# A change to a kernel

A Trainium2 kernel in raw Bass. Each change is traced through the code before it is run; then its result is given, and at the end why.

## The inputs

From the reference program:

~~~python
kernel_name = 'mk_decoder_preln_d1_seqx_r4_2f26c4'
~~~

The reference program's inputs, by name, type and shape:

~~~text
x: float32 [1, 2048, 256]
ctx_1024: float32 [1, 1601, 256]
L0_attn_W_qkv: float32 [256, 768]
L0_attn_b_qkv: float32 [768]
L0_attn_ln_w: float32 [256]
L0_attn_ln_b: float32 [256]
L0_xattn_Wq: float32 [256, 256]
L0_xattn_bq: float32 [256]
L0_xattn_Wk: float32 [256, 256]
L0_xattn_bk: float32 [256]
L0_xattn_Wv: float32 [256, 256]
L0_xattn_bv: float32 [256]
L0_xattn_Wo: float32 [256, 256]
L0_xattn_bo: float32 [256]
L0_ffn_Wq: float32 [256, 256]
L0_ffn_bq: float32 [256]
L0_ffn_Wk: float32 [256, 256]
L0_ffn_bk: float32 [256]
L0_ffn_Wv: float32 [256, 256]
L0_ffn_bv: float32 [256]
L0_ffn_Wo: float32 [256, 256]
L0_ffn_bo: float32 [256]
L0_ffn_router_w: float32 [256, 1]
L0_ffn_router_b: float32 [1]
L0_ffn_W1: float32 [4, 256, 1024]
L0_ffn_b1: float32 [4, 1024]
L0_ffn_W2: float32 [4, 1024, 256]
L0_ffn_b2: float32 [4, 256]
L0_ffn_ln1_g: float32 [256]
L0_ffn_ln1_b: float32 [256]
L0_ffn_ln2_g: float32 [256]
L0_ffn_ln2_b: float32 [256]
~~~

## The kernel

This version passes the check below. Parts that the changes do not touch are left out, as marked.

~~~python
import concourse.bass as bass
from concourse import mybir
from contextlib import ExitStack
def decoder_layer_kernel(nc, io, out):
    fp32, fp16, i32 = mybir.dt.float32, mybir.dt.float16, mybir.dt.int32
    ALU = mybir.AluOpType
    ACT = mybir.ActivationFunctionType
    AX = mybir.AxisListType
    P = 128
    T, C = io["x"].shape[1:]
    S_CTX = io["ctx_1024"].shape[1]
    NT = T // P
    KC = C // P
    GRP = 4
    NG = NT // GRP
    QG = GRP * P
# ... lines 17 to 19 left out
    H, D = 16, C // 16
    SLOT = 64
    MROW = 3 * D
    NCT = -(-S_CTX // P)
    CTX_LAST = S_CTX - (NCT - 1) * P
    ctx = ExitStack()
    with ctx:
# ... lines 27 to 30 left out
        x_sb = sb("x_sb", [P, NT, C])
        src_sb = sb("src_sb", [P, NT, C])
        k_op = sb("k_op", [P, H // 2, T], fp16)
        v_aug = sb("v_aug", [P, NT, H, 2 * D])
        q_arena = sb("q_arena", [P, NT * H * SLOT // 2])
        attn_tok = sb("attn_tok", [P, NT, C])
        p_arena = sb("p_arena", [P, 4 * 1024])
        w_xq = sb("w_xq", [P, KC, C])
        w_xkv = sb("w_xkv", [P, KC, 2 * C])
        w_xo = sb("w_xo", [P, KC, C])
        w_fqkv = sb("w_fqkv", [P, KC, 3 * C])
        w_fo = sb("w_fo", [P, KC, C])
        ROWS = ["xattn_bq", "xattn_bk", "xattn_bv", "xattn_bo", "ffn_bq", "ffn_bk", "ffn_bv", "ffn_bo",
                "ffn_router_w", "ffn_ln1_g", "ffn_ln1_b", "ffn_ln2_g", "ffn_ln2_b"]
        rows = sb("rows", [P, len(ROWS), C])
        def row(name, n=1):
            i = ROWS.index(name)
            return rows[:, i:i + n, :].rearrange("p n c -> p (n c)")
        ident = sb("ident", [P, P])
        ident16 = sb("ident16", [P, P], fp16)
        band_mask = sb("band_mask", [P, 2 * P])
        stat6 = sb("stat6", [P, 4, 6])
# ... lines 53 to 55 left out
        E, F = io["L0_ffn_W1"].shape[0], io["L0_ffn_W1"].shape[2]
# ... lines 57 to 60 left out
        def carve(arena, at, *shape):
            n = 1
            for k in shape:
                n *= k
            v = arena[:, at:at + n]
            if len(shape) == 2:
                v = v.rearrange("p (a b) -> p a b", b=shape[1])
            if len(shape) == 3:
                v = v.rearrange("p (a b c) -> p a b c", b=shape[1], c=shape[2])
            return v
        q_op = q_arena[:, :].bitcast(fp16).rearrange("p (a t) -> p a t", a=H // 2)
        q_tok = sb("q_tok", [P, 2, H, SLOT], fp16)
# ... lines 73 to 80 left out
        xin = carve(p_arena, 0, 2, C)
        xT = carve(p_arena, 512, 2, KC, P)
        s_pair = [ctx.enter_context(nc.psum_tensor(f"s_pair{i}", [P, 1024], fp32)) for i in range(2)]
        singles = [ctx.enter_context(nc.psum_tensor(f"bank{i}", [P, 512], fp32)) for i in range(4, 8)]
        def bank(i):
            return s_pair[i // 2][:, (i % 2) * 512:(i % 2 + 1) * 512] if i < 4 else singles[i - 4][:, :]
# ... lines 87 to 92 left out
        def ticks(eng, n, depth, tick, head=GRP, unroll=GRP):
            loops = (n - head) // unroll
            for t in range(head):
                tick(t, t % unroll)
            with eng.Fori(head // unroll, head // unroll + loops) as g:
                for r in range(unroll):
                    tick(g * unroll + r, r)
            for t in range(head + loops * unroll, n + depth):
                tick(t, t % unroll)
        def tile_at(t, stage, n):
            if isinstance(t, int) and not 0 <= t - stage < n:
                return None
            return t - stage
        def some(t, least=1):
            return not isinstance(t, int) or t >= least
        block = ctx.enter_context(nc.Block())
        def norm_aggr(dve, ring, steps):
            dve.bn_aggr(mean_var[:, ring, :], stat6[:, ring, :]).then_inc(steps, 1)
        def norm_root(act, ring, steps, count, roots):
            act.wait_ge(steps, count + 2)
            act.activation(rstd[:, ring:ring + 1], mean_var[:, ring, 1:2], ACT.Sqrt, bias=eps_col[:, :]).then_inc(roots, 1)
        def norm_apply(dve, i, ring, source, dest, steps, count, roots):
            dve.wait_ge(roots, i + 1)
            dve.reciprocal(rstd[:, ring:ring + 1], rstd[:, ring:ring + 1]).then_inc(steps, 1)
            dve.wait_ge(steps, count + 3)
            dve.tensor_scalar(dest, source, mean_var[:, ring, 0:1], rstd[:, ring:ring + 1],
                              ALU.subtract, ALU.mult).then_inc(steps, 1)
        def band_tensor(pe):
# ... lines 121 to 123 left out
            def tick(t, r):
# ... lines 125 to 164 left out
        def band_scalar(act):
            act.wait_ge(s["const"], 1)
            def tick(t, r):
                if (i := tile_at(t, 3, NT)) is not None:
                    norm_root(act, 2 + (r - 3) % 2, s["band_out"], 5 * i, s["band_root"])
                if (i := tile_at(t, 0, NT)) is not None:
                    norm_root(act, r % 2, s["band_ln"], 4 * i, s["band_ln_root"])
                    act.wait_ge(s["band_xT_ps"], i + 1)
                    if some(i - 1):
                        act.wait_ge(s["band_qkv_ps"], i - 1)
                    act.activation(xT[:, r % 2, :, :], bank(r % 2)[:, 0:C].rearrange("p (k t) -> p k t", k=KC),
                                   ACT.Copy).then_inc(s["band_xT"], 1)
            ticks(act, NT, 3, tick)
        def band_vector(dve):
# ... lines 179 to 181 left out
            def tick(t, r):
# ... lines 183 to 227 left out
        def band_gpsimd(pool):
            pool.wait_ge(s["ld_band"], 16 * 5)
            def tick(t, r):
                if (i := tile_at(t, 1, NT)) is not None:
                    pool.wait_ge(s["band_ln"], 4 * i + 4)
                    pool.tensor_tensor(x_sb[:, i, :], x_sb[:, i, :], band_rows[:, 2, :], ALU.add).then_inc(s["band_xb"], 1)
            ticks(pool, NT, 1, tick)
        def weights_tensor(pe):
# ... lines 236 to 238 left out
            for w in range(4):
                for k in range(KC):
                    for o in range(KC):
                        last = pe.transpose(bank(w)[:, k * C + o * P:k * C + (o + 1) * P],
                                            w_xraw[:, w, o, k * P:(k + 1) * P], ident[:, :])
                last.then_inc(s["xw_ps"], 1)
        def weights_scalar(act):
            for w, dest in enumerate((w_xq[:, :, :], w_xkv[:, :, 0:C], w_xkv[:, :, C:2 * C], w_xo[:, :, :])):
# ... lines 247 to 461 stand in the diff
        nm_T = sb("nm_T", [P, 2, GRP, 32], fp16)
        o_sb = sb("o_sb", [P, QG])
        rden = sb("rden", [P, GRP * 4])
# ... lines 465 to 472 stand in the diff
                self.starts = [min(i * self.width, keys - self.width) for i in range(4)]
                self.s = {n: ctx.enter_context(nc.semaphore(f"{name}_{n}")) for n in (
                    "m_ready", "m_free", "nm", "nm_T", "q_max", "score", "exp", "pv", "o_sb", "recip")}
                self.item_slot, self.result_slot, at = {n: n for n in range(ITEMS + LEAD)}, {}, ITEMS + LEAD
# ... lines 477 to 489 left out
            def items_at(self, b, kt):
                parts = self.parts_at(b, kt)
# ... lines 492 to 497 left out
            def heads_at(self, b, kt):
                halves = [self.item(p // 2)[0] % 2 for p in self.parts_at(b, kt)][:4]
                if sorted(halves) != [0, 0, 1, 1]:
                    halves = [1, 1, 0, 0]
                free = {0: [0, 2], 1: [1, 3]}
                return tuple(free[1 - h].pop(0) for h in halves)
        def attention_tensor(pe, at):
            z = at.s
            def maximum(n, part):
                b, (a, c, qt), slot = n // ITEMS, at.item(n), at.item_slot[n]
                if part == 0 and slot >= 2:
                    pe.wait_ge(z["m_free"], slot - 1)
                rows, pair, at_q = slice(SLOT * (a % 2), SLOT * (a % 2) + MROW), b % 4 * 2 + a // 2, b // 4 * QG + qt * P
                k0 = at.starts[2 * c + part]
                last = pe.matmul(m_tile[slot % 2][:, part * 512:part * 512 + at.width], q_op[rows, pair, at_q:at_q + P],
                                 k_op[rows, pair, k0:k0 + at.width], start=True, stop=True, tile_position=(SLOT * (a % 2), 0))
                if part == 1:
                    last.then_inc(z["m_ready"], 1)
            def score(b, kt, i):
# ... lines 517 to 521 left out
                rows, pair = slice(SLOT * (a % 2), SLOT * (a % 2) + MROW + 1), b % 4 * 2 + a // 2
                pe.matmul(score_bank[k % 3][0:m, :], k_op[rows, pair, kt * P:kt * P + m], q_op[rows, pair, b // 4 * QG:(b // 4 + 1) * QG],
                          start=True, stop=True, tile_position=(SLOT * (a % 2), 0)).then_inc(z["score"], 1)
            def sums(unit, half):
                b, kt = unit // at.n, unit % at.n
                m, low, width = at.tiles[kt][1], half * QG // at.halves, QG // at.halves
# ... lines 528 to 530 left out
                for i, a in enumerate(at.heads_at(b, kt)):
                    last = pe.matmul(o_bank[32 * a:32 * a + 32, low:low + width], v_aug[0:m, kt, b % 4 * 4 + a, :],
                                     at.prob(4 * unit + i)[0:m, low:low + width], start=kt == 0 and half == 0, stop=kt == at.n - 1 and half == at.halves - 1,
                                     tile_position=(0, 32 * a))
                last.then_inc(z["pv"], 1)
            def turn_sums(b):
                slot = at.result_slot[b]
                pe.wait_ge(z["m_free"], slot - 1)
                pe.wait_ge(z["o_sb"], b + 1)
# ... lines 540 to 547 stand in the diff
                    for i in range(4):
                        score(b, kt, i)
                        if i < len(parts):
                            maximum(parts[i] // 2, parts[i] % 2)
                        if i == 1 and at.halves == 2 and unit >= 1:
# ... lines 553 to 582 left out
        def attention_vector(dve, at):
            z = at.s
            def maximum(n):
                b, (a, c, qt), slot = n // ITEMS, at.item(n), at.item_slot[n]
                dve.wait_ge(z["m_ready"], slot + 1)
                dve.tensor_reduce(nm_part[:, b % 2, qt, a, c:c + 1],
                                  m_tile[slot % 2][:, :].rearrange("p (h k) -> p h k", h=2)[:, :, 0:at.width],
                                  AX.XY, ALU.max, negate=True).then_inc(z["m_free"], 1)
                if n % ITEMS == ITEMS - 1:
                    dve.wait_ge(z["m_free"], slot + 1)
                    dve.tensor_reduce(nm[:, b % 2, :, 0:4], nm_part[:, b % 2, :, :, :], AX.X, ALU.min).then_inc(z["nm"], 1)
                    dve.wait_ge(z["nm"], b + 1)
                    if b >= 2:
                        dve.wait_ge(z["q_max"], 16 * 16 * (b - 1))
                    dve.transpose(nm_T[:, b % 2, :, :].rearrange("p q r -> p (q r)"),
                                  nm[:, b % 2, :, :].rearrange("p q r -> p (q r)")).then_inc(z["nm_T"], 1)
# ... lines 599 to 619 left out
        def attention_sync(sp, at):
            z = at.s
            for b in range(BLOCKS):
                sp.wait_ge(z["nm_T"], b + 1)
                for a in range(4):
                    for qt in range(GRP):
# ... lines 626 to 636 stand in the diff
            def tick(t, r):
                if (i := tile_at(t, 0, NT)) is not None:
                    if some(i - 1):
                        pool.wait_ge(post["post_aT_ps"], i - 1)
                    pool.tensor_copy(at_in[:, r % 2, :], attn_tok[:, i, :]).then_inc(post["post_at"], 1)
                if (i := tile_at(t, 3, NT)) is not None:
                    pool.wait_ge(post["post_norm"], i + 1)
                    if some(i - 1):
                        pool.wait_ge(post["post_key"], i - 1)
                    pool.tensor_tensor(product[:, (r - 3) % 2, :], src_sb[:, i, :], row("ffn_router_w"), ALU.mult).then_inc(post["post_product"], 1)
            ticks(pool, NT, 3, tick, HEAD, 2)
        def post_tensor(pe):
            z = post
            def tick(t, r):
# ... lines 651 to 665 left out
        def post_scalar(act):
            z = post
            def tick(t, r):
# ... lines 669 to 683 left out
        def post_vector(dve):
            z = post
            def tick(t, r):
# ... lines 687 to 741 left out
        place = small(E, NT)
        counts, full, first = small(E), small(E, NT), small(E)
        tiles_of, place_f = small(E), small(NT)
        after, slot_f = small(NS, E), small(NS)
        slot_expert = small(NS).bitcast(i32)
        dest, place_in, place_tile = (small(NT).bitcast(i32) for _ in range(3))
# ... lines 748 to 761 left out
        def moe_sync(sp):
# ... lines 763 to 766 left out
            sp.dma_start(w2_sb.rearrange("p (e c n) -> p e c n", e=E, c=FC),
                         io["L0_ffn_W2"].rearrange("e (c p) n -> p e c n", p=P)).then_inc(z["moe_weights"], 16)
            sp.dma_start(b2_rows, io["L0_ffn_b2"].rearrange("e n -> (e n)").partition_broadcast(P)).then_inc(z["moe_weights"], 16)
            for g in range(NG):
                sp.wait_ge(post["post_norm"], GRP * (g + 1))
                sp.dma_start(by_tile(x_rows)[:, GRP * g:GRP * (g + 1), :], src_sb[:, GRP * g:GRP * (g + 1), :]).then_inc(z["moe_rows_stored"], 16)
            sp.wait_ge(z["moe_stored0"], 16 * (NS - NS // 2))
            sp.wait_ge(z["moe_stored1"], 16 * (NS // 2))
        def moe_constants(pool):
# ... lines 776 to 778 left out
            pool.memset(before_token, 1.0).then_inc(z["moe_consts"], 1)
            pool.memset(ones, 1.0).then_inc(z["moe_consts"], 1)
# ... lines 781 to 787 stand in the diff
            z = moe
            pool.wait_ge(z["moe_rows_stored"], 16 * (1 + NG))
# ... lines 790 to 809 left out
        def moe_tensor(pe):
# ... lines 811 to 824 left out
            def tick(t, r):
# ... lines 826 to 854 left out
        def moe_scalar(act):
# ... lines 856 to 859 left out
            def tick(t, r):
                if (i := tile_at(t, 1, NS)) is not None:
                    e = act.value_load(slot_expert[0:1, bass.ds(i, 1)], min_val=0, max_val=E - 1)
                if (i := tile_at(t, 2, NS)) is not None:
                    q = (r - 2) % 2
                    act.wait_ge(z["moe_b1"], i + 1)
                    for c in range(FC):
                        if c % 4 == 0:
                            act.wait_ge(z["moe_h_ps"], FC * i + c + 4)
                        act.activation(hidden[:, q, c, :], bank(2 * q + c // 4)[:, (c % 4) * P:(c % 4 + 1) * P], ACT.Relu,
                                       bias=b1_use[:, c:c + 1]).then_inc(z["moe_relu"], 1)
# ... lines 871 to 882 left out
        def moe_vector(dve):
# ... lines 884 to 960 left out
            def tick(t, r):
# ... lines 962 to 997 left out
        def _(sp):
# ... lines 999 to 1004 left out
            sp.dma_start(band_rows[:, 2, :], io["L0_attn_ln_b"].partition_broadcast(P)).then_inc(s["ld_band"], 16)
            sp.dma_start(x_sb[:, GRP:NT, :], x_view[:, GRP:NT, :]).then_inc(s["ld_x"], 16)
            for w, n in enumerate(("Wq", "Wk", "Wv", "Wo")):
                sp.dma_start(w_xraw[:, w, :, :], io["L0_xattn_" + n].rearrange("(o p) i -> p o i", p=P)).then_inc(s["ld_xw"], 16)
            for n in ROWS:
                v = io["L0_" + n]
                v = v.rearrange("c o -> (c o)") if len(v.shape) == 2 else v
                sp.dma_start(row(n), v.partition_broadcast(P)).then_inc(s["ld_rows"], 16)
            sp.dma_start(b1_col[:, :, :], io["L0_ffn_b1"].rearrange("e (c p) -> p e c", p=P),
                         allow_slow_non_contiguous=True).then_inc(s["ld_small"], 16)
            sp.dma_start(router_bias[:, :], io["L0_ffn_router_b"].partition_broadcast(P)).then_inc(s["ld_small"], 16)
            for w, n in enumerate(("Wq", "Wk", "Wv")):
# ... lines 1017 to 1023 stand in the diff
            moe_sync(sp)
        @block.gpsimd
        def _(pool):
            pool.memset(eps_col[:, :], EPS).then_inc(s["const"], 1)
            pool.memset(ident[:, :], 0.0).then_inc(s["const_zero"], 1)
            pool.memset(ident16[:, :], 0.0).then_inc(s["const_zero"], 1)
# ... lines 1030 to 1039 left out
            pool.memset(v_aug[:, :, :, D:2 * D], 0.0).then_inc(s["v_const"], 1)
            pool.wait_ge(s["v_const"], 1)
            pool.memset(v_aug[:, :, :, D:D + 1], 1.0).then_inc(s["v_const"], 1)
            for q in range(2):
                pool.memset(k_tok[:, q, :, MROW:SLOT], 0.0).then_inc(s["k_const"], 1)
            pool.wait_ge(s["k_const"], 2)
            for q in range(2):
                pool.memset(k_tok[:, q, :, MROW:MROW + 1], 1.0).then_inc(s["k_const"], 1)
# ... lines 1048 to 1060 stand in the diff
        @block.tensor
        def _(pe):
            band_tensor(pe)
            weights_tensor(pe)
            pe.wait_ge(s["band_st"], NT)
            pe.wait_ge(s["band_out"], 5 * NT)
# ... lines 1067 to 1083 stand in the diff
            moe_tensor(pe)
        @block.scalar
# ... lines 1086 to 1095 stand in the diff
        @block.vector
        def _(dve):
# ... lines 1098 to 1107 stand in the diff
_NAMES = ["x", "ctx_1024"] + ["L0_attn_" + n for n in ("W_qkv", "b_qkv", "ln_w", "ln_b")] + \
    ["L0_xattn_" + n for n in ("Wq", "bq", "Wk", "bk", "Wv", "bv", "Wo", "bo")] + \
    ["L0_ffn_" + n for n in ("Wq", "bq", "Wk", "bk", "Wv", "bv", "Wo", "bo", "router_w", "router_b",
                             "W1", "b1", "W2", "b2", "ln1_g", "ln1_b", "ln2_g", "ln2_b")]
def kernel(**inputs):
# ... lines 1113 to 1117 left out
    arrays, io = {}, {}
    for name in _NAMES:
        a = _np.ascontiguousarray(inputs[name])
        arrays[f"in_{name}"] = a
        io[name] = nc.dram_tensor(f"in_{name}", a.shape, _mybir.dt.from_np(a.dtype), kind="ExternalInput").ap()
# ... lines 1123 to 1127 left out
~~~

## The check

Each version is built for the chip and then run in the instruction-level simulator with its race detector on. The run must end, and the outputs must be finite and agree with the reference within bounds. A version can fail by a data race, a semaphore race, a deadlock, NaN or inf, wrong values, a read of memory that it has not written, or a refusal by the build. The simulator fills memory that was never written with NaN and refuses most reads of bytes that still belong to an earlier tile.

## Change 1, to the kernel above

~~~diff
--- before.py
+++ after.py
@@ -247,215 +247,291 @@
                 act.wait_ge(s["xw_ps"], w + 1)
                 act.activation(dest, bank(w).rearrange("p (k n) -> p k n", k=KC), ACT.Copy).then_inc(s["xw"], 1)
         HEAD = 6
+        ITEMS = 32
+        LEAD = 12
         qk32 = carve(p_arena, 1024, 2, 2 * C)
         k_tok = carve(p_arena, 2048, 2, H * SLOT // 2)
         k_tok = k_tok.rearrange("p a b -> p (a b)").bitcast(fp16).rearrange("p (a h s) -> p a h s", h=H, s=SLOT)
-        at_in = carve(p_arena, 3072, 2, C)
+        beside_in = carve(p_arena, 3072, 2, C)
         aT = carve(p_arena, 3584, 2, KC, P)
+        def half(i, r):
+            return i // 2 if isinstance(i, int) else (i - r % 2) // 2
+        def turned_rows(arena):
+            return arena[:, :, :].rearrange("p i (k t) -> p i k t", k=KC)
+        def by_head(v):
+            return v.rearrange("p (h d) -> p h d", h=H)
         class Stage:
-            def __init__(self, name, tiles, weights, width, bias, has_q, has_kv, front=None, loaded=None, beside=False):
-                self.name, self.tiles, self.weights, self.width = name, tiles, weights, width
-                self.bias, self.has_q, self.has_kv, self.front, self.loaded = bias, has_q, has_kv, front, loaded
+            def __init__(self, name, tiles, kept_T, k=None, q=None, front=None, loaded=None, beside=False):
+                self.name, self.tiles, self.k, self.q, self.front, self.loaded = name, tiles, k, q, front, loaded
                 self.f = 1 if front else 0
-                self.s = {n: ctx.enter_context(nc.semaphore(f"{name}_{n}")) for n in (
-                    "in0", "in1", "ln", "root", "xT_ps", "xT", "proj", "sum", "v", "hi", "split", "copy", "kT", "kop", "qT", "qop",
-                    "at", "aT_ps", "aT", "o_ps", "kept", "res", "res_bias")}
-                self.xin, self.xT = (at_in, aT) if beside else (xin, xT)
-                self.qk = qk32[:, :, C:2 * C] if beside else qk32
-                self.xT_bank, self.proj_banks = (0, (1, 5)) if beside else (2, (3, 4))
-            def rows(self, t):
-                return CTX_LAST if self.loaded and isinstance(t, int) and t == NCT - 1 else P
+                self.kept_T = turned_rows(kept_T)
+                names = ["xT_ps", "xT"] + (["in0", "in1"] if loaded else ["ln", "root"])
+                names += ["aT_ps", "aT", "o_ps", "kept", "res", "res_bias"] if front else []
+                names += ["k_proj", "k_sum", "k_hi", "k_lo", "k_dup", "kT", "kop"] if k else []
+                names += ["q_proj", "q_sum", "q_hi", "q_lo", "q_dup", "qT", "qop"] if q else []
+                self.s = {n: ctx.enter_context(nc.semaphore(f"{name}_{n}")) for n in names}
+                self.xin, self.xT_bank, self.q_bank = (beside_in, 0, 1) if beside else (xin, 2, 5)
+            def rows(self, i):
+                return CTX_LAST if self.loaded and i == NCT - 1 else P
+            def tile(self, t, stage):
+                return t - stage if 0 <= t - stage < self.tiles else None
+            def q_tile(self, t, stage):
+                return t - stage if self.q and 0 <= t - stage < GRP else None
         def stage_tensor(pe, st):
-            z, f, n = st.s, st.f, st.tiles
-            def tick(t, r):
-                if (i := tile_at(t, f + 2, n)) is not None:
-                    q, m = (r - f - 2) % 2, st.rows(i)
+            z, f = st.s, st.f
+            def tick(t):
+                if st.k and (i := st.tile(t, f + 2)) is not None:
                     pe.wait_ge(z["xT"], i + 1)
-                    if some(i - 1):
-                        pe.wait_ge(z["split"], i - 1)
-                    for at in range(0, st.width, 512):
-                        w = min(512, st.width - at)
-                        dest = bank(st.proj_banks[q] if at == 0 else 5)[0:m, 0:w]
-                        if at and some(i):
-                            pe.wait_ge(z["v"], i)
-                        for k in range(KC):
-                            last = pe.matmul(dest, st.xT[:, q, k, 0:m], st.weights[:, k, at:at + w],
-                                             start=k == 0, stop=k == KC - 1)
-                    last.then_inc(z["proj"], 1)
-                if (i := tile_at(t, f + 1, n)) is not None:
-                    q, m = (r - f - 1) % 2, st.rows(i)
+                    if i >= 2:
+                        pe.wait_ge(z["k_sum"], i - 1)
+                    m = st.rows(i)
+                    for k in range(KC):
+                        last = pe.matmul(bank(3 + i % 2)[0:m, 0:C], st.kept_T[:, i, k, 0:m], st.k[0][:, k, :], start=k == 0, stop=k == KC - 1)
+                    last.then_inc(z["k_proj"], 1)
+                if (i := st.q_tile(t, f + 2)) is not None:
+                    pe.wait_ge(z["xT"], i + 1)
+                    if i:
+                        pe.wait_ge(z["q_sum"], i)
+                    for k in range(KC):
+                        last = pe.matmul(bank(st.q_bank)[:, 0:C], st.kept_T[:, i, k, :], st.q[0][:, k, :], start=k == 0, stop=k == KC - 1)
+                    last.then_inc(z["q_proj"], 1)
+                if (i := st.tile(t, f + 1)) is not None:
+                    m = st.rows(i)
                     if st.loaded:
-                        pe.wait_ge(z[f"in{q}"], 16 * half(i, r - f - 1) + 16)
+                        pe.wait_ge(z[f"in{i % 2}"], 16 * (i // 2) + 16)
                     else:
                         pe.wait_ge(z["ln"], 4 * i + 4)
-                    if some(i):
+                    if i:
                         pe.wait_ge(z["xT"], i)
                     for k in range(KC):
-                        last = pe.transpose(bank(st.xT_bank)[:, k * P:k * P + m], st.xin[0:m, q, k * P:(k + 1) * P], ident[0:m, 0:m])
+                        last = pe.transpose(bank(st.xT_bank)[:, k * P:k * P + m], st.xin[0:m, i % 2, k * P:(k + 1) * P], ident[0:m, 0:m])
                     last.then_inc(z["xT_ps"], 1)
-                if st.front and (i := tile_at(t, 1, n)) is not None:
+                if st.front and (i := st.tile(t, 1)) is not None:
                     pe.wait_ge(z["aT"], i + 1)
-                    if some(i):
+                    if i:
                         pe.wait_ge(z["res"], i)
                     for k in range(KC):
-                        last = pe.matmul(bank(1)[:, 0:C], aT[:, (r - 1) % 2, k, :], st.front[:, k, :],
-                                         start=k == 0, stop=k == KC - 1)
+                        last = pe.matmul(bank(1)[:, 0:C], aT[:, i % 2, k, :], st.front[:, k, :], start=k == 0, stop=k == KC - 1)
                     last.then_inc(z["o_ps"], 1)
-                if st.front and (i := tile_at(t, 0, n)) is not None:
-                    pe.wait_ge(z["at"], i + 1)
-                    if some(i):
+                if st.front and (i := st.tile(t, 0)) is not None:
+                    if i:
                         pe.wait_ge(z["aT"], i)
                     for k in range(KC):
-                        last = pe.transpose(bank(0)[:, k * P:(k + 1) * P], at_in[:, r % 2, k * P:(k + 1) * P], ident[:, :])
+                        last = pe.transpose(bank(0)[:, k * P:(k + 1) * P], attn_tok[:, i, k * P:(k + 1) * P], ident[:, :])
                     last.then_inc(z["aT_ps"], 1)
-                if st.has_kv and (i := tile_at(t, f + 3, n)) is not None:
-                    q, m = (r - f - 3) % 2, st.rows(i)
-                    pe.wait_ge(z["split"], i + 1)
-                    pe.wait_ge(z["copy"], i + 1)
-                    if some(i):
+                if st.k and (i := st.tile(t, f + 3)) is not None:
+                    m = st.rows(i)
+                    pe.wait_ge(z["k_lo"], i + 1)
+                    pe.wait_ge(z["k_dup"], i + 1)
+                    if i:
                         pe.wait_ge(z["kop"], i)
                     for pair in range(H // 2):
                         last = pe.transpose(bank(6).bitcast(fp16)[:, pair * P:pair * P + m],
-                                            k_tok[0:m, q, 2 * pair:2 * pair + 2, :].rearrange("p h s -> p (h s)"),
+                                            k_tok[0:m, i % 2, 2 * pair:2 * pair + 2, :].rearrange("p h s -> p (h s)"),
                                             ident16[0:m, 0:m])
                     last.then_inc(z["kT"], 1)
-                if st.has_q and (i := tile_at(t, f + 3, n)) is not None:
-                    q = (r - f - 3) % 2
-                    pe.wait_ge(z["split"], i + 1)
-                    pe.wait_ge(z["copy"], i + 1)
-                    if some(i):
+                if (i := st.q_tile(t, f + 3)) is not None:
+                    pe.wait_ge(z["q_lo"], i + 1)
+                    pe.wait_ge(z["q_dup"], i + 1)
+                    if i:
                         pe.wait_ge(z["qop"], i)
                     for pair in range(H // 2):
                         last = pe.transpose(bank(7).bitcast(fp16)[:, pair * P:(pair + 1) * P],
-                                            q_tok[:, q, 2 * pair:2 * pair + 2, :].rearrange("p h s -> p (h s)"), ident16[:, :])
+                                            q_tok[:, i % 2, 2 * pair:2 * pair + 2, :].rearrange("p h s -> p (h s)"), ident16[:, :])
                     last.then_inc(z["qT"], 1)
             return tick
         def stage_scalar(act, st):
-            z, f, n = st.s, st.f, st.tiles
-            def tick(t, r):
-                if (i := tile_at(t, f + 1, n)) is not None:
-                    q, m = (r - f - 1) % 2, st.rows(i)
+            z, f = st.s, st.f
+            def tick(t):
+                if (i := st.tile(t, f + 1)) is not None:
+                    m = st.rows(i)
                     act.wait_ge(z["xT_ps"], i + 1)
-                    if some(i - 1):
-                        act.wait_ge(z["proj"], i - 1)
-                    act.activation(st.xT[:, q, :, 0:m], bank(st.xT_bank)[:, 0:C].rearrange("p (k t) -> p k t", k=KC)[:, :, 0:m],
+                    act.activation(st.kept_T[:, i, :, 0:m], bank(st.xT_bank)[:, 0:C].rearrange("p (k t) -> p k t", k=KC)[:, :, 0:m],
                                    ACT.Copy).then_inc(z["xT"], 1)
-                if st.front and (i := tile_at(t, 0, n)) is not None:
+                if st.front and (i := st.tile(t, 0)) is not None:
                     act.wait_ge(z["aT_ps"], i + 1)
-                    if some(i - 1):
+                    if i >= 2:
                         act.wait_ge(z["o_ps"], i - 1)
-                    act.activation(aT[:, r % 2, :, :], bank(0)[:, 0:C].rearrange("p (k t) -> p k t", k=KC),
+                    act.activation(aT[:, i % 2, :, :], bank(0)[:, 0:C].rearrange("p (k t) -> p k t", k=KC),
                                    ACT.Copy).then_inc(z["aT"], 1)
-                if (i := tile_at(t, f + 2, n)) is not None:
-                    q, m = (r - f - 2) % 2, st.rows(i)
-                    act.wait_ge(z["hi"], i + 1)
-                    if st.has_q:
-                        last = act.activation(q_tok[0:m, q, :, D:2 * D], q_tok[0:m, q, :, 0:D], ACT.Copy)
-                    if st.has_kv:
-                        last = act.activation(k_tok[0:m, q, :, 2 * D:3 * D], k_tok[0:m, q, :, 0:D], ACT.Copy)
-                    last.then_inc(z["copy"], 1)
-                if not st.loaded and (i := tile_at(t, f, n)) is not None:
-                    norm_root(act, (r - f) % 2, z["ln"], 4 * i, z["root"])
-                if st.has_kv and (i := tile_at(t, f + 3, n)) is not None:
+                if st.k and (i := st.tile(t, f + 2)) is not None:
+                    m = st.rows(i)
+                    act.wait_ge(z["k_hi"], i + 1)
+                    act.activation(k_tok[0:m, i % 2, :, 2 * D:3 * D], k_tok[0:m, i % 2, :, 0:D], ACT.Copy).then_inc(z["k_dup"], 1)
+                if (i := st.q_tile(t, f + 2)) is not None:
+                    act.wait_ge(z["q_hi"], i + 1)
+                    act.activation(q_tok[:, i % 2, :, D:2 * D], q_tok[:, i % 2, :, 0:D], ACT.Copy).then_inc(z["q_dup"], 1)
+                if not st.loaded and (i := st.tile(t, f)) is not None:
+                    norm_root(act, i % 2, z["ln"], 4 * i, z["root"])
+                if st.k and (i := st.tile(t, f + 3)) is not None:
                     m = st.rows(i)
                     act.wait_ge(z["kT"], i + 1)
-                    act.activation(k_op[:, :, bass.ds(i * P, m)],
-                                   bank(6).bitcast(fp16).rearrange("p (h t) -> p h t", t=P)[:, :, 0:m],
+                    act.activation(k_op[:, :, i * P:i * P + m], bank(6).bitcast(fp16).rearrange("p (h t) -> p h t", t=P)[:, :, 0:m],
                                    ACT.Copy).then_inc(z["kop"], 1)
-                if st.has_q and (i := tile_at(t, f + 3, n)) is not None:
+                if (i := st.q_tile(t, f + 3)) is not None:
                     act.wait_ge(z["qT"], i + 1)
-                    act.activation(q_op[:, :, bass.ds(i * P, P)],
-                                   bank(7).bitcast(fp16).rearrange("p (h t) -> p h t", t=P),
+                    act.activation(q_op[:, :, i * P:(i + 1) * P], bank(7).bitcast(fp16).rearrange("p (h t) -> p h t", t=P),
                                    ACT.Copy).then_inc(z["qop"], 1)
             return tick
         def stage_vector(dve, st):
-            z, f, n = st.s, st.f, st.tiles
-            ck = C if st.has_q else 0
-            first = C * (st.has_q + st.has_kv)
-            def tick(t, r):
-                i, b = tile_at(t, f + 2, n), None if st.loaded else tile_at(t, f, n)
+            z, f = st.s, st.f
+            def tick(t):
+                i, qi, b = st.tile(t, f + 2) if st.k else None, st.q_tile(t, f + 2), None if st.loaded else st.tile(t, f)
                 if i is not None:
-                    q, m = (r - f - 2) % 2, st.rows(i)
-                    dve.wait_ge(z["proj"], i + 1)
-                    dve.tensor_tensor(st.qk[0:m, q, 0:first], bank(st.proj_banks[q])[0:m, 0:first], row(st.bias, first // C)[0:m, :],
-                                      ALU.add).then_inc(z["sum"], 1)
+                    m, k32 = st.rows(i), qk32[:, i % 2, C:2 * C]
+                    dve.wait_ge(z["k_proj"], i + 1)
+                    dve.tensor_tensor(k32[0:m, :], bank(3 + i % 2)[0:m, 0:C], row(st.k[1])[0:m, :], ALU.add).then_inc(z["k_sum"], 1)
+                if qi is not None:
+                    q32 = qk32[:, qi % 2, 0:C]
+                    dve.wait_ge(z["q_proj"], qi + 1)
+                    dve.tensor_tensor(q32, bank(st.q_bank)[:, 0:C], row(st.q[1]), ALU.add).then_inc(z["q_sum"], 1)
                 if st.front and b is not None:
                     dve.wait_ge(z["o_ps"], b + 1)
                     dve.wait_ge(z["res_bias"], b + 1)
                     dve.tensor_tensor(x_sb[:, b, :], bank(1)[:, 0:C], x_sb[:, b, :], ALU.add).then_inc(z["res"], 1)
                     dve.wait_ge(z["res"], b + 1)
-                if i is not None and st.has_kv:
-                    v_ps = bank(5)[0:m, 0:C] if first == 2 * C else bank(st.proj_banks[q])[0:m, C:2 * C]
-                    dve.tensor_tensor(v_aug[0:m, i, :, 0:D], v_ps.rearrange("p (h d) -> p h d", h=H),
-                                      row(st.bias, 3)[0:m, first:first + C].rearrange("p (h d) -> p h d", h=H)
-                                      if st.has_q else row(st.bias, 2)[0:m, C:2 * C].rearrange("p (h d) -> p h d", h=H),
-                                      ALU.add).then_inc(z["v"], 1)
+                if i is not None:
+                    dve.wait_ge(z["k_sum"], i + 1)
+                    if i >= 2:
+                        dve.wait_ge(z["kT"], i - 1)
+                    dve.tensor_copy(k_tok[0:m, i % 2, :, 0:D], by_head(k32[0:m, :])).then_inc(z["k_hi"], 1)
+                if qi is not None:
+                    dve.wait_ge(z["q_sum"], qi + 1)
+                    if qi >= 2:
+                        dve.wait_ge(z["qT"], qi - 1)
+                    dve.tensor_copy(q_tok[:, qi % 2, :, 0:D], by_head(q32)).then_inc(z["q_hi"], 1)
                 if b is not None:
-                    dve.bn_stats(stat6[:, (r - f) % 2, :], x_sb[:, b, :]).then_inc(z["ln"], 1)
+                    dve.bn_stats(stat6[:, b % 2, :], x_sb[:, b, :]).then_inc(z["ln"], 1)
+                if i is not None:
+                    dve.wait_ge(z["k_hi"], i + 1)
+                    dve.tensor_tensor(k_tok[0:m, i % 2, :, D:2 * D], by_head(k32[0:m, :]), k_tok[0:m, i % 2, :, 0:D], ALU.subtract).then_inc(z["k_lo"], 1)
+                if qi is not None:
+                    dve.wait_ge(z["q_hi"], qi + 1)
+                    dve.tensor_tensor(q_tok[:, qi % 2, :, 2 * D:3 * D], by_head(q32), q_tok[:, qi % 2, :, 0:D], ALU.subtract).then_inc(z["q_lo"], 1)
+                if b is not None:
                     dve.wait_ge(z["ln"], 4 * b + 1)
-                if i is not None:
-                    dve.wait_ge(z["sum"], i + 1)
-                    parts = []
-                    if st.has_q:
-                        if some(i - 1):
-                            dve.wait_ge(z["qT"], i - 1)
-                        parts.append((q_tok[0:m, q, :, :], 2 * D, st.qk[0:m, q, 0:C].rearrange("p (h d) -> p h d", h=H)))
-                    if st.has_kv:
-                        if some(i - 1):
-                            dve.wait_ge(z["kT"], i - 1)
-                        parts.append((k_tok[0:m, q, :, :], D, st.qk[0:m, q, ck:ck + C].rearrange("p (h d) -> p h d", h=H)))
-                    for op, _, full in parts:
-                        last = dve.tensor_copy(op[:, :, 0:D], full)
-                    last.then_inc(z["hi"], 1)
-                    dve.wait_ge(z["hi"], i + 1)
-                    for op, lo, full in parts:
-                        last = dve.tensor_tensor(op[:, :, lo:lo + D], full, op[:, :, 0:D], ALU.subtract)
-                    last.then_inc(z["split"], 1)
-                if not st.loaded and (i := tile_at(t, f, n)) is not None:
-                    norm_aggr(dve, (r - f) % 2, z["ln"])
-                    if some(i - 1):
-                        dve.wait_ge(z["xT_ps"], i - 1)
+                    norm_aggr(dve, b % 2, z["ln"])
+                    if b >= 2:
+                        dve.wait_ge(z["xT_ps"], b - 1)
                         if st.front:
-                            dve.wait_ge(z["kept"], i - 1)
-                    norm_apply(dve, i, (r - f) % 2, x_sb[:, i, :], st.xin[:, (r - f) % 2, :], z["ln"], 4 * i, z["root"])
+                            dve.wait_ge(z["kept"], b - 1)
+                    norm_apply(dve, b, b % 2, x_sb[:, b, :], st.xin[:, b % 2, :], z["ln"], 4 * b, z["root"])
             return tick
         def stage_gpsimd(pool, st):
-            z, f, n = st.s, st.f, st.tiles
-            def tick(t, r):
-                if st.front and (i := tile_at(t, 0, n)) is not None:
-                    if some(i - 1):
-                        pool.wait_ge(z["aT_ps"], i - 1)
+            z = st.s
+            def tick(t):
+                if (i := st.tile(t, 0)) is not None:
                     pool.tensor_tensor(x_sb[:, i, :], x_sb[:, i, :], row("xattn_bo"), ALU.add).then_inc(z["res_bias"], 1)
-                    pool.tensor_copy(at_in[:, r % 2, :], attn_tok[:, i, :]).then_inc(z["at"], 1)
-                if st.front and (i := tile_at(t, f + 1, n)) is not None:
+                if (i := st.tile(t, 2)) is not None:
                     pool.wait_ge(z["ln"], 4 * i + 4)
-                    pool.tensor_tensor(src_sb[:, i, :], st.xin[:, (r - f - 1) % 2, :], row("ffn_bo"), ALU.add).then_inc(z["kept"], 1)
-            ticks(pool, n, f + 3, tick, HEAD, 2)
-        def half(i, r):
-            return i // 2 if isinstance(i, int) else (i - r % 2) // 2
+                    pool.tensor_tensor(src_sb[:, i, :], st.xin[:, i % 2, :], row("ffn_bo"), ALU.add).then_inc(z["kept"], 1)
+            return tick
         def stage_sync(sp, st):
-            z, n = st.s, st.tiles
-            def tick(t, r):
-                m = st.rows(t)
-                if some(t - 1):
-                    sp.wait_ge(z["xT_ps"], t - 1)
-                sp.dma_start(xin[0:m, r % 2, :], st.loaded[bass.ds(t * P, m), :]).then_inc(z[f"in{r % 2}"], 16)
-            ticks(sp, n, 0, tick, HEAD, 2)
-        ctx_kv = Stage("ctx", NCT, w_xkv, 2 * C, "xattn_bk", has_q=False, has_kv=True, loaded=io["ctx_1024"][0])
-        cross_q = Stage("xq", NT, w_xq, C, "xattn_bq", has_q=True, has_kv=False, beside=True)
-        self_qkv = Stage("self", NT, w_fqkv, 3 * C, "ffn_bq", has_q=True, has_kv=True, front=w_xo)
-        def run_stage(eng, tick_of, st):
-            ticks(eng, st.tiles, st.f + 3, tick_of(eng, st), HEAD, 2)
-        def run_beside(eng, tick_of, a, b):
-            tick_a, tick_b = tick_of(eng, a), tick_of(eng, b)
-            def tick(t, r):
-                tick_a(t, r)
-                tick_b(t, r)
-            ticks(eng, a.tiles, b.tiles - a.tiles + 3, tick, HEAD, 2)
+            z = st.s
+            for i in range(st.tiles):
+                m = st.rows(i)
+                if i >= 2:
+                    sp.wait_ge(z["xT_ps"], i - 1)
+                sp.dma_start(xin[0:m, i % 2, :], st.loaded[i * P:i * P + m, :]).then_inc(z[f"in{i % 2}"], 16)
+        def run_stages(eng, tick_of, *stages):
+            run = [(st, tick_of(eng, st)) for st in stages]
+            for t in range(max(st.tiles + st.f + 3 for st in stages)):
+                for st, tick in run:
+                    tick(t)
+        ctx_k = Stage("ctx", NCT, attn_tok, k=(w_xkv[:, :, 0:C], "xattn_bk"), loaded=io["ctx_1024"][0])
+        cross_q = Stage("xq", NT, src_sb, q=(w_xq[:, :, :], "xattn_bq"), beside=True)
+        self_qk = Stage("self", NT, attn_tok, k=(w_fqkv[:, :, C:2 * C], "ffn_bk"), q=(w_fqkv[:, :, 0:C], "ffn_bq"), front=w_xo)
+        class Late:
+            QUERIES = NT - GRP
+            def __init__(self, name, keys, keys_T, v, queries, q):
+                self.keys, self.keys_T, self.v, self.queries, self.q = keys, turned_rows(keys_T), v, queries, q
+                self.queries_T = queries.kept_T
+                self.s = {n: ctx.enter_context(nc.semaphore(f"{name}_late_{n}")) for n in (
+                    "v_ps", "v", "v_bias", "q_ps", "q32", "q_sum", "q_hi", "q_lo", "q_dup", "qT", "qop")}
+                self.tiles = -(-keys // P)
+            def rows(self, i):
+                return min(P, self.keys - i * P)
+            def query_at(self, n):
+                return n // 3 if n % 3 == 0 and n // 3 < self.QUERIES else None
+            def value_at(self, n):
+                i = n // 3 if n % 3 == 1 and n // 3 < self.QUERIES + 2 else n // 3 + 2 if n % 3 == 0 and n // 3 >= self.QUERIES else None
+                return i if i is not None and i < self.tiles else None
+            def turn_at(self, n):
+                return n // 3 - 1 if n % 3 == 2 and 0 < n // 3 <= self.QUERIES else None
+            def dup_at(self, n):
+                return n // 3 if n % 3 == 2 and n // 3 < self.QUERIES else None
+        v_bank, q32_bank, turn_bank = bank(4), bank(5), bank(6)
+        q32_ring = carve(p_arena, 1024, 2, C)
+        def late_tensor(pe, lt, n):
+            z = lt.s
+            if (j := lt.query_at(n)) is not None:
+                if j:
+                    pe.wait_ge(z["q32"], j)
+                for k in range(KC):
+                    last = pe.matmul(q32_bank[:, 0:C], lt.queries_T[:, GRP + j, k, :], lt.q[0][:, k, :], start=k == 0, stop=k == KC - 1)
+                last.then_inc(z["q_ps"], 1)
+            if (i := lt.value_at(n)) is not None:
+                m = lt.rows(i)
+                if i:
+                    pe.wait_ge(z["v"], i)
+                for k in range(KC):
+                    last = pe.matmul(v_bank[0:m, 0:C], lt.keys_T[:, i, k, 0:m], lt.v[0][:, k, :], start=k == 0, stop=k == KC - 1)
+                last.then_inc(z["v_ps"], 1)
+            if (j := lt.turn_at(n)) is not None:
+                pe.wait_ge(z["q_lo"], j + 1)
+                pe.wait_ge(z["q_dup"], j + 1)
+                if j:
+                    pe.wait_ge(z["qop"], j)
+                for pair in range(H // 2):
+                    last = pe.transpose(turn_bank.bitcast(fp16)[:, pair * P:(pair + 1) * P],
+                                        q_tok[:, j % 2, 2 * pair:2 * pair + 2, :].rearrange("p h s -> p (h s)"), ident16[:, :])
+                last.then_inc(z["qT"], 1)
+        def late_tensor_done(pe, lt):
+            pe.wait_ge(lt.s["v"], lt.tiles)
+            pe.wait_ge(lt.s["q32"], lt.QUERIES)
+            pe.wait_ge(lt.s["qop"], lt.QUERIES)
+            pe.wait_ge(lt.s["v_bias"], lt.tiles)
+        def late_scalar(act, lt):
+            z = lt.s
+            for n in range(ITEMS + LEAD):
+                if (j := lt.query_at(n)) is not None:
+                    act.wait_ge(z["q_ps"], j + 1)
+                    if j >= 2:
+                        act.wait_ge(z["q_lo"], j - 1)
+                    act.activation(q32_ring[:, j % 2, :], q32_bank[:, 0:C], ACT.Copy).then_inc(z["q32"], 1)
+                if (i := lt.value_at(n)) is not None:
+                    m = lt.rows(i)
+                    act.wait_ge(z["v_ps"], i + 1)
+                    act.activation(v_aug[0:m, i, :, 0:D], by_head(v_bank[0:m, 0:C]), ACT.Copy).then_inc(z["v"], 1)
+                if (j := lt.dup_at(n)) is not None:
+                    act.wait_ge(z["q_hi"], j + 1)
+                    act.activation(q_tok[:, j % 2, :, D:2 * D], q_tok[:, j % 2, :, 0:D], ACT.Copy).then_inc(z["q_dup"], 1)
+                if (j := lt.turn_at(n)) is not None:
+                    act.wait_ge(z["qT"], j + 1)
+                    act.activation(q_op[:, :, (GRP + j) * P:(GRP + j + 1) * P], turn_bank.bitcast(fp16).rearrange("p (h t) -> p h t", t=P),
+                                   ACT.Copy).then_inc(z["qop"], 1)
+        def late_gpsimd(pool, lt):
+            z = lt.s
+            pool.wait_ge(lt.queries.s["qT"], GRP)
+            for n in range(ITEMS + LEAD):
+                if (j := lt.query_at(n)) is not None:
+                    q32 = q32_ring[:, j % 2, :]
+                    pool.wait_ge(z["q32"], j + 1)
+                    pool.tensor_tensor(q32, q32, row(lt.q[1]), ALU.add).then_inc(z["q_sum"], 1)
+                    pool.wait_ge(z["q_sum"], j + 1)
+                    if j >= 2:
+                        pool.wait_ge(z["qT"], j - 1)
+                    pool.tensor_copy(q_tok[:, j % 2, :, 0:D], by_head(q32)).then_inc(z["q_hi"], 1)
+                    pool.wait_ge(z["q_hi"], j + 1)
+                    pool.tensor_tensor(q_tok[:, j % 2, :, 2 * D:3 * D], by_head(q32), q_tok[:, j % 2, :, 0:D], ALU.subtract).then_inc(z["q_lo"], 1)
+                if (i := lt.value_at(n)) is not None:
+                    m = lt.rows(i)
+                    pool.wait_ge(z["v"], i + 1)
+                    pool.tensor_tensor(v_aug[0:m, i, :, 0:D], v_aug[0:m, i, :, 0:D], by_head(row(lt.v[1])[0:m, :]), ALU.add).then_inc(z["v_bias"], 1)
+        cross_late = Late("x", S_CTX, attn_tok, (w_xkv[:, :, C:2 * C], "xattn_bv"), cross_q, (w_xq[:, :, :], "xattn_bq"))
+        self_late = Late("s", T, attn_tok, (w_fqkv[:, :, 2 * C:3 * C], "ffn_bv"), self_qk, (w_fqkv[:, :, 0:C], "ffn_bq"))
         SCALE = float(D) ** -0.5
         BLOCKS = 4 * NG
-        ITEMS = 32
-        LEAD = 12
         RESULT_AT = 3
         nm_part = sb("nm_part", [P, 2, GRP, 4, 2])
         nm = sb("nm", [P, 2, GRP, 32], fp16)
@@ -465,8 +541,9 @@
         prob_ring = carve(p_arena, 0, 8, QG)
         m_tile, score_bank, o_bank = s_pair, [bank(i) for i in range(4, 7)], bank(7)
         class Attention:
-            def __init__(self, name, keys, halves):
+            def __init__(self, name, keys, late, halves):
                 self.halves = halves
+                self.late = late
                 self.tiles = [(i, min(P, keys - i * P)) for i in range(-(-keys // P))]
                 self.n = len(self.tiles)
                 self.width = -(-keys // 4)
@@ -540,8 +617,11 @@
                 for q in range(GRP):
                     last = pe.transpose(m_tile[slot % 2][:, q * P:(q + 1) * P], o_sb[:, q * P:(q + 1) * P], ident[:, :])
                 last.then_inc(z["m_ready"], 1)
-            for part in range(2 * (ITEMS + LEAD)):
-                maximum(part // 2, part % 2)
+            for n in range(ITEMS + LEAD):
+                maximum(n, 0)
+                maximum(n, 1)
+                late_tensor(pe, at.late, n)
+            late_tensor_done(pe, at.late)
             for b in range(BLOCKS):
                 for kt in range(at.n):
                     parts, unit = at.parts_at(b, kt), at.n * b + kt
@@ -626,11 +706,12 @@
                         row, at_q = SLOT * (a % 2) + MROW, b // 4 * QG + qt * P
                         sp.dma_start(q_op[row:row + 1, b % 4 * 2 + a // 2, at_q:at_q + P].rearrange("p (i r) -> p i r", i=4),
                                      nm_T[a:P:32, b % 2, qt, :]).then_inc(z["q_max"], 16)
-        cross = Attention("cross", S_CTX, 2)
-        selfa = Attention("selfa", T, 2)
+        cross = Attention("cross", S_CTX, cross_late, 2)
+        selfa = Attention("selfa", T, self_late, 2)
         post = sems(*("post_" + n for n in ("at", "aT_ps", "aT", "o_ps", "ln", "root", "norm", "apply", "product", "key")))
         post_sum = band_tmp
         product = xin
+        at_in = beside_in
         key = carve(p_arena, 1024, NT)
         def post_gpsimd(pool):
             pool.wait_ge(selfa.s["m_free"], selfa.slots)
@@ -781,7 +862,7 @@
             pool.wait_ge(z["moe_consts"], 4)
             pool.affine_select(out=before_token, in_=before_token, compare_op=ALU.is_ge, fill=0.0, base=-1,
                                pattern=[[1, P]], channel_multiplier=-1).then_inc(z["moe_consts"], 1)
-            pool.wait_ge(self_qkv.s["ln"], 4 * NT)
+            pool.wait_ge(self_qk.s["ln"], 4 * NT)
             pool.tensor_tensor(x_sb[:, :, :], x_sb[:, :, :], row("ffn_ln2_b").unsqueeze(1).broadcast_to([P, NT, C]),
                                ALU.add).then_inc(moe["moe_xb"], 1)
         def moe_gpsimd(pool):
@@ -1017,7 +1098,7 @@
                 sp.dma_start(w_fqkv[:, :, w * C:(w + 1) * C], io["L0_ffn_" + n].rearrange("(k p) n -> p k n", p=P)).then_inc(s["ld_fw"], 16)
             sp.dma_start(w_fo[:, :, :], io["L0_ffn_Wo"].rearrange("(k p) n -> p k n", p=P)).then_inc(s["ld_fw"], 16)
             sp.wait_ge(s["band_xT_ps"], NT)
-            stage_sync(sp, ctx_kv)
+            stage_sync(sp, ctx_k)
             attention_sync(sp, cross)
             moe_store(sp)
             attention_sync(sp, selfa)
@@ -1048,13 +1129,15 @@
             pool.memset(q_tok[:, :, :, MROW:SLOT], 0.0).then_inc(s["q_const"], 1)
             pool.memset(nm[:, :, :, :], 0.0).then_inc(s["q_const"], 1)
             band_gpsimd(pool)
+            late_gpsimd(pool, cross_late)
             pool.wait_ge(cross.s["m_free"], cross.slots)
             for q in range(2):
                 pool.memset(k_tok[:, q, :, MROW:SLOT], 0.0).then_inc(s["k_const"], 1)
             pool.wait_ge(s["k_const"], 6)
             for q in range(2):
                 pool.memset(k_tok[:, q, :, MROW:MROW + 1], 1.0).then_inc(s["k_const"], 1)
-            stage_gpsimd(pool, self_qkv)
+            run_stages(pool, stage_gpsimd, self_qk)
+            late_gpsimd(pool, self_late)
             moe_constants(pool)
             post_gpsimd(pool)
             moe_gpsimd(pool)
@@ -1067,17 +1150,17 @@
             pe.wait_ge(s["xw"], 4)
             pe.wait_ge(s["k_const"], 4)
             pe.wait_ge(s["q_const"], 1)
-            run_beside(pe, stage_tensor, ctx_kv, cross_q)
-            pe.wait_ge(cross_q.s["qop"], NT)
+            run_stages(pe, stage_tensor, ctx_k, cross_q)
+            pe.wait_ge(cross_q.s["qop"], GRP)
             pe.wait_ge(s["v_const"], 2)
-            pe.wait_ge(ctx_kv.s["kop"], NCT)
+            pe.wait_ge(ctx_k.s["kop"], NCT)
             attention_tensor(pe, cross)
             pe.wait_ge(cross.s["m_free"], cross.slots)
             pe.wait_ge(s["k_const"], 8)
             pe.wait_ge(s["ld_fw"], 16 * 4)
-            run_stage(pe, stage_tensor, self_qkv)
-            pe.wait_ge(self_qkv.s["kop"], NT)
-            pe.wait_ge(self_qkv.s["qop"], NT)
+            run_stages(pe, stage_tensor, self_qk)
+            pe.wait_ge(self_qk.s["kop"], NT)
+            pe.wait_ge(self_qk.s["qop"], GRP)
             attention_tensor(pe, selfa)
             pe.wait_ge(selfa.s["m_free"], selfa.slots)
             post_tensor(pe)
@@ -1086,10 +1169,12 @@
         def _(act):
             band_scalar(act)
             weights_scalar(act)
-            run_beside(act, stage_scalar, ctx_kv, cross_q)
+            run_stages(act, stage_scalar, ctx_k, cross_q)
+            late_scalar(act, cross_late)
             attention_scalar(act, cross)
-            run_stage(act, stage_scalar, self_qkv)
-            act.wait_ge(self_qkv.s["kept"], NT)
+            run_stages(act, stage_scalar, self_qk)
+            act.wait_ge(self_qk.s["kept"], NT)
+            late_scalar(act, self_late)
             attention_scalar(act, selfa)
             post_scalar(act)
             moe_scalar(act)
@@ -1098,10 +1183,10 @@
             band_vector(dve)
             dve.wait_ge(s["ld_rows"], 16 * len(ROWS))
             dve.wait_ge(s["xw_ps"], 4)
-            run_beside(dve, stage_vector, ctx_kv, cross_q)
+            run_stages(dve, stage_vector, ctx_k, cross_q)
             dve.wait_ge(s["q_const"], 2)
             attention_vector(dve, cross)
-            run_stage(dve, stage_vector, self_qkv)
+            run_stages(dve, stage_vector, self_qk)
             attention_vector(dve, selfa)
             post_vector(dve)
             moe_vector(dve)
~~~

### Trace

1. The hunks in order.
- Stage rewrite: `Stage` loses V and projects K for all tiles and Q for the first `GRP` tiles only. Turned inputs are kept in `kept_T` (`attn_tok` or `src_sb`). Semaphores split into `k_*` and `q_*`. Banks are 0/1/2, 3/4, 5, 6, 7, and `at_in` becomes `beside_in`.
- New `Late`: V for all tiles and Q for tiles `GRP..NT-1`, on banks 4, 5, 6. It adds `q32_ring` at p_arena 1024, semaphores `v_ps, v, v_bias, q_ps, q32, q_*`, and index helpers over `n` in `range(ITEMS + LEAD)` = 0..43.
- `Attention` takes `late`. `attention_tensor` interleaves `late_tensor(pe, at.late, n)` with the two maxima of item n.
- `at_in = beside_in` for post.
- `self_qkv` becomes `self_qk` in moe constants, and `ctx_kv` becomes `ctx_k` in sync.
- Pool adds `late_gpsimd` twice; ACT adds `late_scalar` before each attention; PE waits change to `GRP` for qop.

2. Sizes. `bank(w)` holds `KC` blocks of C in 512 columns, so C = 256 and KC = 2 fit, giving D = 16 and MROW = 48. Arena: xin 0..512, qk32 1024..2048, k_tok 2048..3072, beside_in 3072..3584, aT 3584..4096. `q32_ring` takes 1024..1536. `width` = keys/4 must fit a 512 column half, so T ≤ 2048 and NT ≤ 16. NT is a multiple of 4. No buffer grows in SBUF; only views are added.

3. Stage, first ticks (ctx_k f=0, cross_q f=0). At t=0 DVE runs bn_stats for tile 0, ACT takes the root, DVE applies. At t=1 PE transposes tile 0 after `pe.wait_ge(z["ln"], 4 * i + 4)`; ACT copies it into `kept_T[:, 0]`. At t=2 PE waits `xT` 1 and projects K, and Q for cross_q. At t=3 it turns `k_tok` after `k_lo` and `k_dup`. DVE rewrites k_tok slot 0 for i=2 after `kT` ≥ 1, which t=3 gives. Does any engine wait on its own later tick? DVE's t=4 wait for kT 1 is met by PE's t=3. This closes.

4. Does self_qk overwrite `attn_tok` before it is read? PE transposes `attn_tok[:, i]` at tick i; ACT writes `kept_T[:, i]` after `xT_ps` i+1, which PE issues at tick i+2. The Trainium skill states that PE matmuls complete in program order, so the read is over. Closed by `act.wait_ge(z["xT_ps"], i + 1)`.

5. Does `q32_ring` collide with qk32? ACT's first write waits `q_ps` 1. PE issues that matmul after `pe.wait_ge(ctx_k.s["kop"], NCT)` and qop GRP, which follow `k_lo` and `q_lo`, the last DVE reads of qk32. Closed. Banks 4, 5 and 6 are released by the same waits. Does `prob_ring` overwrite it early? ACT starts attention only after its last `z["qT"]` wait, which follows `q_lo`. Closed.

6. Late query side with NT=16: QUERIES = 12, `query_at` gives j = 0..11 at n = 0, 3, .. 33. `dup_at` gives j at n = 3j+2, `turn_at` gives j at n = 3j+5, last at n = 38. Pool for j=2 (n=6) waits `qT` ≥ 1, from n=5. PE at n=3 waits q32 ≥ 1, from ACT at n=0. Middle trip j=6: n=18 matmul waits q32 6, turn at n=23 waits q_lo 7 and qop 6. All are in order. `late_tensor_done` waits q32 and qop 12, and 12 occur. Closed.

7. Late value side for self_late, tiles = T/128 = 16:
`i = n // 3 if n % 3 == 1 and n // 3 < self.QUERIES + 2 else n // 3 + 2 if n % 3 == 0 and n // 3 >= self.QUERIES else None`.
n=1 → 0, n=4 → 1, n=19 → 6, n=34 → 11. Then n=36: n % 3 is 0 and 12 ≥ 12, so i = 14. n=37: 12 < 14, so i = 12. n=39: i = 15. n=40: i = 13. n=42: i = 16, refused by `i < self.tiles`. Every tile is visited once, but in the order 0..11, 14, 12, 15, 13.

8. Do the waits tolerate that order? PE uses `if i: pe.wait_ge(z["v"], i)`. At n=36 it waits v ≥ 14. The increments of `v` are one per value item in `late_scalar`, behind `act.wait_ge(z["v_ps"], i + 1)`. By n=34 PE has issued 12 value groups, so v_ps ends at 12 and v at 12. ACT at n=36 waits v_ps ≥ 15. Pool at n=36 waits v ≥ 15. PE cannot pass its own wait at n=36, behind which the next v_ps would come. No other printed line increments `v` or `v_ps` of this object. PE and ACT wait on each other for ever.

9. Does another T escape? i = NT-2 comes at n = 3(NT-4), and i = NT-4 one item later at n+1. v is NT-4 then, and the wait asks NT-2. For NT = 8: n=12 asks 6 with v=4. For NT = 12: n=24 asks 10 with v=8. With NT ≤ 16, n is at most 36, inside the 44 items. Every allowed size stalls in self_late.

10. Cross late: tiles = NCT. With NCT = 8 and QUERIES = 12 only the `n % 3 == 1` branch yields tiles, at n = 1..22, in order, and `v` reaches 8. It passes. If NCT were as large as NT-1, the same stall would come already here. Either way the class is the same.

11. Remaining places. `v_aug` columns D.. are set by Pool memsets before, and D columns by ACT then Pool, waited by `pe.wait_ge(lt.s["v_bias"], lt.tiles)`. `src_sb`, holding cross_q's turned queries, is overwritten by Pool's `kept` only after `cross.s["m_free"]` reaches its slots, which PE's late phase precedes. `k_op` and early `q_op` columns are written before attention; late `q_op` columns are covered by the `qop` wait. No Pool operand is in PSUM: `late_gpsimd` touches q32_ring, q_tok, v_aug and the bias rows only. The exact line where the attention result frees `attn_tok` is left out.

12. Weighing: the printed lines show no race or illegal operand ahead of the stall. The stall in step 8 is certain on every schedule, as it follows from counts alone. The forecast is a hang in the late value projection of the self attention, PE waiting for `v` ≥ 14 while it stands at 12.

Verdict before the run: it deadlocks (chance of passing: 3 in 100).

### Result

The version failed with a data race.

~~~text
PsumBankConflict: PSUM bank conflict (core 0): Activation READ(s_pair0) and the earlier PE WRITE(s_pair0) both use PSUM bank 0, partitions 0-31, and nothing orders them: the earlier instruction is PE instruction #533 and engine Activation is only synchronized with PE instructions through #532.
Prior Instruction I-2033 :  PE Matmult wait:S[ctx_kop]>=13 out=[dt.float32@s_pair0_set:[[1024, 128], [1, 401]]] in=[dt.float16@k_op_set+1048576:[[16384, 48], [1, 401]], dt.float16@q_arena_set+1048576:[[16384, 48], [1, 128]]] start_tensor_calc=True stop_tensor_calc=True tile_size=(64, 128) tile_position=(64, 0) 
Current Instruction I-15373 : ACT Activation wait:S[xq_xT_ps]>=16 out=[dt.float32@src_sb_set+3840:[[4096, 128], [1, 256]]] in=[dt.float32@s_pair0_set:[[1024, 128], [1, 256]], 0, 1, 0] func=ActivationFunctionType.Copy  update:S[xq_xT]++1
~~~

## Trying a fix

The message sets ACT's `src_sb` copy of bank 0 (`xq_xT_ps` 16, the sixteenth and last tile) against the first `maximum` matmul, PE #533, which overwrites that bank after waiting for `ctx_kop` 13. `cross_q` turns 16 tiles but now projects four, so the changed wait `cross_q.s["qop"], GRP` says nothing of its last copies; the wait for `ctx_k`'s 13 tiles does not cover the last copy either. PE must wait for `xT` at `NT`; put before the attention, that wait also orders `late_tensor`'s reads of `src_sb`. `self_qk` projects K for every tile, so `kop` at `NT` covers it. Steps 7 and 8 hold as a second fault: `value_at` gives tile 14 before 12, and PE waits for `v` 14 at 12. The values must come in ascending order.

~~~diff
--- before.py
+++ after.py
@@ -455,5 +455,5 @@
                 return n // 3 if n % 3 == 0 and n // 3 < self.QUERIES else None
             def value_at(self, n):
-                i = n // 3 if n % 3 == 1 and n // 3 < self.QUERIES + 2 else n // 3 + 2 if n % 3 == 0 and n // 3 >= self.QUERIES else None
+                i = n // 3 if n % 3 == 1 and n // 3 < self.QUERIES else 2 * (n // 3) - self.QUERIES + n % 3 if n % 3 < 2 and n // 3 >= self.QUERIES else None
                 return i if i is not None and i < self.tiles else None
             def turn_at(self, n):
@@ -1153,4 +1153,5 @@
             run_stages(pe, stage_tensor, ctx_k, cross_q)
             pe.wait_ge(cross_q.s["qop"], GRP)
+            pe.wait_ge(cross_q.s["xT"], NT)
             pe.wait_ge(s["v_const"], 2)
             pe.wait_ge(ctx_k.s["kop"], NCT)
~~~

All 16 `xT` increments come from the ACT stage and need nothing later from PE, so the new wait ends and puts every bank 0 copy before #533. Values now run 0..11 at n = 1..34, then 12, 13, 14, 15 at n = 36, 37, 39, 40; the context's 13 tiles end at n = 36. Each `v` wait asks for the previous tile. What remains is a conflict in left-out attention or expert lines, a smaller risk. Chance of passing: 83 in 100.

The patched version passed the check.

The run confirms both hunks together (not run on a chip). The `xT` wait cures the race: it orders the last tile's copy before the first `maximum`, and gives up only an overlap that bank 0 forbids. Any place on PE between `run_stages(pe, stage_tensor, ctx_k, cross_q)` and `attention_tensor(pe, cross)` would serve as well. The `value_at` hunk was not tested alone; the stall it removes rests on the counts.

## Why change 1 failed

The deciding rule comes from the Trainium skill's PSUM page: accesses by two engines to one bank and quadrant must be ordered. Before the change, `qop` ≥ `NT` gave that order, because the ACT signals `qop` for a tile after that tile's `xT` copy. The page says that such a collision raises `PSUM_COLLISION` and returns wrong read data. The matmul could also overwrite the last tile before it is read, so a chip would be exposed too (not run).

The second fault falls under another rule: a wait for a count ends only if the increments up to that count do not themselves need a later instruction of the waiting engine. `pe.wait_ge(z["v"], i)` takes the tile's number for the number of values already made, which is right only while tiles come in ascending order with none left out.

The trace in hindsight. Step 5 stopped short. It rightly cleared "Banks 4, 5 and 6" but never asked who last reads banks 0 to 3, which `m_tile` = `s_pair` writes first. Step 12 is false: a race does stand ahead of the stall, in printed lines, and the run failed by it and not by the forecast hang. Step 1 had listed "PE waits change to `GRP` for qop", but no step asked what the old `NT` had protected. Setting `q_tile`, limited to `GRP`, beside `tile`, which runs to 16, shows tiles 4 to 15 with a bank 0 copy and no `qop` of their own. PE's own `pe.wait_ge(z["xT"], i)` before each transpose covers the copies up to tile 14, so only the copy of tile 15, the one in the message, was left open.

Step 10 tried `NCT` = 8; the message shows 13. The failing version's `value_at` then refuses 14 at n=36 and gives 12 at n=37, with `v` = 12, so the cross attention does not stall there.

The arithmetic of steps 7 and 8 holds for `self_late` with 16 tiles. The race came first, so no run reached that deadlock, and the patched version removes it.

To carry over. When a change shortens a final wait from all tiles to the first few, list every PSUM bank and every other buffer that the remaining tiles still use, and find the wait, direct or through other waits, that orders the last use of each before a conflicting access of the next phase. In a PSUM bank and quadrant, any access by another engine conflicts.
